# Four-stage graph network: two GAT layers, edge sum, HGT, mean aggregation

A Trainium2 kernel in raw Bass, and a series of changes to it. Each change is traced through the code, then its result is given.

The kernel keeps node features in SBUF as 50 tiles of 128 nodes and runs a chain of graph layers over 200,000 edges. Each engine's program is collected in `parts` and played out in one block, with semaphores as the only order between engines and also between dependent vector instructions. `node_pass` takes five tiles per group: vector prepares `hs`, tensor transposes it, scalar copies it to `hT`, tensor projects it, vector evacuates the result and sync stores it to a DRAM table. `edge_pass` gathers table rows for the edges, forms messages, sums them per destination tile on tensor and merges them into `ACC` on vector, with a running maximum in `MX` for the softmax layers. Between phases `meeting` gathers all engines, has gpsimd clear that phase's semaphores and releases the engines again.

## The inputs

The reference program's inputs, by name, type and shape:

~~~text
x: float32 [6250, 128]
src: int32 [200000]
dst: int32 [200000]
edge_attr_17: float32 [200000, 17]
edge_type_16: int32 [200000]
node_type_8: int32 [6250]
L0_gnn_W1: float32 [128, 128]
L0_gnn_att_src1: float32 [4, 32]
L0_gnn_att_dst1: float32 [4, 32]
L0_gnn_b1: float32 [128]
L0_gnn_W2: float32 [128, 128]
L0_gnn_att_src2: float32 [1, 128]
L0_gnn_att_dst2: float32 [1, 128]
L0_gnn_b2: float32 [128]
L1_gnn_W_src: float32 [128, 128]
L1_gnn_b_src: float32 [128]
L1_gnn_W_dst: float32 [128, 128]
L1_gnn_b_dst: float32 [128]
L1_gnn_W_edge: float32 [128, 17]
L1_gnn_b_edge: float32 [128]
L1_gnn_prelu_a: float32 []
L1_gnn_gamma: float32 [128]
L1_gnn_beta: float32 [128]
L2_gnn_k_weight: float32 [8, 128, 128]
L2_gnn_q_weight: float32 [8, 128, 128]
L2_gnn_v_weight: float32 [8, 128, 128]
L2_gnn_a_weight: float32 [8, 128, 128]
L2_gnn_relation_pri: float32 [16, 8]
L2_gnn_relation_att: float32 [16, 8, 16, 16]
L2_gnn_relation_msg: float32 [16, 8, 16, 16]
L2_gnn_skip: float32 [8, 8]
L3_gnn_W: float32 [128, 256]
L3_gnn_b: float32 [128]
~~~

## The kernel

This version passes the check below. Parts that the changes do not touch are left out, as marked.

~~~python
from contextlib import ExitStack
import numpy as np
import concourse.bass as bass
from concourse import mybir
ALU = mybir.AluOpType
ACT = mybir.ActivationFunctionType
AX = mybir.AxisListType
F32 = mybir.dt.float32
I32 = mybir.dt.int32
P = 128
N = 6250
E = 200000
D = 128
NODE_TILES = -(-N // P)
TAIL = N - (NODE_TILES - 1) * P
NT = NODE_TILES + 1
NP = NT * P
G = 2
EB = G * P
NB = -(-E // EB)
U = 4
V = U * G
STEPS = -(-(NB + NODE_TILES - 1) // (2 * U)) * (2 * U)
NI = STEPS // U
ST = 104
NST = STEPS // ST
assert NST * ST == STEPS and ST % U == 0 and ST <= P
IPT = ST // U
GT = 5
NG = NT // GT
TYPES = 8
RELS = 16
ATTRS = 17
BIG = 1.0e30
LN_EPS = 1e-5
PAD_DST = 1 << 20
ROW = 264
def build(nc, src_rows, dst_rows, etype_rows, attr_t, x, node_type, W1, att_src1, att_dst1, b1, W2, att_src2,
# ... lines 39 to 41 left out
    with ctx:
        def sb(name, shape, dt=F32):
            return ctx.enter_context(nc.sbuf_tensor(name, shape, dt))
        phase = {"ctx": ExitStack(), "sems": []}
        def sem(name):
            s = phase["ctx"].enter_context(nc.semaphore(name))
            phase["sems"].append(s)
            return s
        X = sb("X", [P, NT, D])
        Y = sb("Y", [P, NT, D])
        LK = sb("LK", [P, NT, D])
        ACC = sb("ACC", [P, NT * 136])
        MX = sb("MX", [P, NT, 8])
# ... lines 55 to 66 left out
        def carve(specs):
# ... lines 68 to 71 left out
            assert at <= 19640, at
            return found
        psum = [ctx.enter_context(nc.psum_tensor(f"ps{i}", [P, 1024], F32)) for i in range(4)]
        tab_132 = nc.dram_tensor("tab_gat1", [NP, 136], F32, kind="Internal").ap()
        tab_129 = nc.dram_tensor("tab_gat2", [NP, 130], F32, kind="Internal").ap()
        tab_sum = nc.dram_tensor("tab_sum", [NP, 128], F32, kind="Internal").ap()
        tab_rel = nc.dram_tensor("tab_rel", [NP * RELS, 264], F32, kind="Internal").ap()
        tab_mean = nc.dram_tensor("tab_mean", [NP, 129], F32, kind="Internal").ap()
        parts = {"sync": [], "gpsimd": [], "scalar": [], "vector": [], "tensor": []}
        def part(engine):
            def add(fn):
                parts[engine].append(fn)
                return fn
            return add
        def wait(e, s, v):
            if isinstance(v, int) and v <= 0:
                return
            e.wait_ge(s, v)
        def swdge_sem(name):
            return ctx.enter_context(nc.semaphore(name))
        s_met = ctx.enter_context(nc.semaphore("s_met"))
        s_cleared = ctx.enter_context(nc.semaphore("s_cleared"))
        met = [0]
        def move(e, to, of):
            return e.tensor_scalar(to, of, 1.0, None, ALU.mult)
        def meeting():
            met[0] += 1
            k, sems = met[0], phase["sems"]
            def other(e):
                e.sem_inc(s_met, 1)
                e.wait_ge(s_cleared, k)
            def clearing(e):
                e.wait_ge(s_met, (len(parts) - 1) * k)
                for s in sems:
                    e.sem_clear(s)
                e.sem_inc(s_cleared, 1)
            for eng in parts:
                parts[eng].append(clearing if eng == "gpsimd" else other)
            phase["ctx"].close()
            phase["ctx"], phase["sems"] = ExitStack(), []
        s_iota = sem("s_iota")
        s_const = sem("s_const")
        s_x = sem("s_x")
        @part("gpsimd")
        def _(e):
            e.iota(iota[:, :], pattern=[[1, P]], base=0, channel_multiplier=0,
                   allow_small_or_imprecise_dtypes=True).then_inc(s_iota, 1)
            e.iota(iota_p[:, :], pattern=[[0, 1]], base=0, channel_multiplier=1,
                   allow_small_or_imprecise_dtypes=True).then_inc(s_iota, 1)
            e.memset(ones[:, :], 1.0).then_inc(s_iota, 1)
        @part("vector")
        def _(e):
            e.wait_ge(s_iota, 3)
            e.tensor_scalar(ident[:, :], iota[:, :], iota_p[:, 0:1], None, ALU.is_equal).then_inc(s_const, 1)
            e.wait_ge(s_const, 1)
        @part("tensor")
        def _(e):
            e.wait_ge(s_const, 1)
        @part("sync")
        def _(e):
            e.dma_start(X[:, :, :], x).then_inc(s_x, 16)
            e.wait_ge(s_x, 16)
        w = carve([("first", NB), ("last", NB), ("cnt", 8), ("lt", NB), ("krow", STEPS), ("ge0", STEPS),
                   ("ge1", STEPS), ("upper", P), ("kcol", 8), ("bcol", NST), ("tcol", NST), ("bidx", NST),
                   ("thr", 2), ("rows", 3 * EB), ("rowsf", 3 * EB), ("c128", 1), ("brow", STEPS), ("fl", 2 * NB)])
        s_fl = sem("s_first_last")
        s_kio = sem("s_step_iota")
        vS = sem("v_steps")
        pS0 = sem("p_steps")
        s_rows = swdge_sem("s_step_rows")
        vR = sem("v_step_rows")
        pR0 = sem("p_step_rows")
        NTT = NODE_TILES
        flrow = w["fl"][0:1, :].rearrange("p (a b) -> p a b", a=2)
        @part("sync")
        def _(e, w=w):
            e.dma_start(flrow[:, 0, :].bitcast(I32), dst_rows[:, 0:1].rearrange("b o -> o b"),
                        allow_slow_non_contiguous=True).then_inc(s_fl, 16)
            e.dma_start(flrow[:, 1, :].bitcast(I32), dst_rows[:, EB - 1:EB].rearrange("b o -> o b"),
                        allow_slow_non_contiguous=True).then_inc(s_fl, 16)
        @part("gpsimd")
        def _(e, w=w):
            e.iota(w["krow"], pattern=[[1, STEPS]], base=0, channel_multiplier=0,
                   allow_small_or_imprecise_dtypes=True).then_inc(s_kio, 1)
            e.iota(w["kcol"][:, 0:NST], pattern=[[ST, NST]], base=0, channel_multiplier=1,
                   allow_small_or_imprecise_dtypes=True).then_inc(s_kio, 1)
# ... lines 158 to 160 left out
        def _(e, w=w):
            n = [0]
            def done(ins):
                n[0] += 1
                ins.then_inc(vS, 1)
                e.wait_ge(vS, n[0])
# ... lines 167 to 175 left out
            T = slice(0, NTT)
# ... lines 177 to 194 left out
            S = slice(0, ST)
# ... lines 196 to 249 left out
        def _(e, w=w):
            e.wait_ge(vS, 24)
            for j in range(NST):
                if j:
                    e.wait_ge(vR, 10 * (j - 1) + 4)
                for a, rows in enumerate((src_rows, dst_rows, etype_rows)):
                    e.indirect_dma_start(w["rows"][0:ST, a * EB:(a + 1) * EB].bitcast(I32), None, rows,
                                         bass.IndirectOffsetOnAxis(ap=w["bidx"][0:ST, j:j + 1].bitcast(I32), axis=0)
                                         ).then_inc(s_rows, 16)
# ... lines 259 to 261 left out
            def _(e):
                e.wait_ge(s_before, count)
                e.activation(ap, ap, ACT.Sqrt).then_inc(s, 1)
# ... lines 265 to 271 left out
                def done(ins):
                    n[0] += 1
                    ins.then_inc(vL, 1)
                    e.wait_ge(vL, n[0])
# ... lines 276 to 284 left out
        def node_pass(name, normed, width, weights, tab, tw, evac, evac_count, w):
            vH, pT, aT, pY, vE = (sem(f"{x}_{name}") for x in ("v_in", "p_turn", "a_turn", "p_proj", "v_out"))
            s_st = [sem(f"s_{name}_store{i}") for i in range(2)]
            hs = w["hs"].rearrange("p (a c) -> p a c", a=2)
            hT = w["hT"].rearrange("p (a c) -> p a c", a=2)
            ob = w["ob"].rearrange("p (a t c) -> p a t c", a=2, t=GT)
            wide = GT * D
            tab_v = tab.rearrange("(t p) c -> p t c", p=P)
            @part("vector")
            def _(e):
                with e.Fori(0, NG // 2) as i:
                    for par in range(2):
                        n = 2 * i + par
                        t = bass.ds(n * GT, GT)
                        o = hs[:, par, :].rearrange("p (t d) -> p t d", t=GT)
                        if normed:
                            e.scalar_tensor_tensor(o, Y[:, t, :], 0.0, rstd[:, t].unsqueeze(2).to_broadcast([P, GT, D]),
                                                   ALU.max, ALU.mult).then_inc(vH, 1)
                        else:
                            move(e, o, Y[:, t, :]).then_inc(vH, 1)
                        e.wait_ge(pY, n + 1)
                        e.wait_ge(s_st[par], 16 * i)
                        k = [0]
                        def done(ins):
                            k[0] += 1
                            ins.then_inc(vE, 1)
                            e.wait_ge(vE, evac_count * n + k[0])
                        evac(e, t, ob[:, par], done)
                        assert k[0] == evac_count
            @part("tensor")
            def _(e):
                with e.Fori(0, NG // 2) as i:
                    for par in range(2):
                        n = 2 * i + par
                        e.wait_ge(vH, n + 1)
                        for j in range(GT):
                            ins = e.transpose(psum[0][:, j * D:(j + 1) * D], hs[:, par, j * D:(j + 1) * D], ident[:, :])
                        ins.then_inc(pT, 1)
                        e.wait_ge(aT, n + 1)
# ... lines 324 to 329 left out
            def _(e):
                with e.Fori(0, NG // 2) as i:
                    for par in range(2):
                        n = 2 * i + par
                        e.wait_ge(pT, n + 1)
                        e.activation(hT[:, par, :], psum[0][:, 0:wide], ACT.Copy).then_inc(aT, 1)
            @part("sync")
            def _(e):
                with e.Fori(0, NG // 2) as i:
                    for par in range(2):
                        n = 2 * i + par
                        e.wait_ge(vE, evac_count * (n + 1))
                        e.dma_start(tab_v[:, bass.ds(n * GT, GT), :], ob[:, par, :, 0:tw]).then_inc(s_st[par], 16)
                for q in s_st:
                    e.wait_ge(q, 16 * (NG // 2))
        def proj(j0, j1, c0, c1):
            return psum[1 + j0 // 2][:, :].rearrange("p (j c) -> p j c", j=2)[:, 0:j1 - j0, c0:c1]
        PAIRS = [(0, 2), (2, 4), (4, 5)]
        def edge_pass(name, kind, H, C, tab, rw, idx, w, acc_w):
            soft = kind in ("gat", "hgt")
            GW = H * (C + 1) if soft else acc_w
            voff = D if kind == "hgt" else 0
            lw = {"gat": H, "hgt": D, "sum": D, "mean": 0}[kind]
            R = U * H
            acc = ACC[:, 0:NT * acc_w].rearrange("p (t c) -> p t c", c=acc_w)
            st = w["st"].bitcast(I32).rearrange("p (a v) -> p a v", a=2)
            g_ = w["g"].rearrange("p (a v c) -> p a v c", a=2, v=V)
            O = w["O"].rearrange("p (a v c) -> p a v c", a=2, v=V)
# ... lines 358 to 361 left out
            if lw:
                OT = w["OT"].rearrange("p (a v c) -> p a v c", a=2, v=V)
                pT, aT, pL = sem(f"p_{name}_turn"), sem(f"a_{name}_turn"), sem(f"p_{name}_lookup")
                psQ = psum[1][:, 0:V * lw].rearrange("p (v c) -> p v c", v=V)
            psS = psum[2][:, :].rearrange("p (u c) -> p u c", u=U)
            if soft:
                lo = w["lo"].rearrange("p (a c) -> p a c", a=2)
                dlr = w["dlr"].rearrange("p (a c) -> p a c", a=2)
                Rm = w["R"].rearrange("p (a v c) -> p a v c", a=2, v=V)
                pR, pB, pBb, vB, vC, vD, aX, vF, aW = (sem(f"{x}_{name}") for x in (
                    "p_rows", "p_cols", "p_cols_begun", "v_logits", "v_scans", "v_diff", "a_exp", "v_newmax", "a_scale"))
                psR = psum[3][:, 0:512].rearrange("p (a c) -> p a c", a=2)
                psB = psum[3][:, 512:512 + 3 * G * R].rearrange("p (a c) -> p a c", a=3)
                ne, fl, dr, fw, m, ml = (w[x] for x in ("ne", "fl", "dr", "fw", "m", "ml"))
                dif, ex, mk, mn, dd, ab, tmp = (w[x] for x in ("dif", "ex", "mk", "mn", "dd", "ab", "tmp"))
                CB, CC, CD, CF, CG = (2 if kind == "gat" else 2), 7, 2, 2 + 3 * U + 1, 1 + 2 * U
            elif kind == "sum":
                z = w["z"]
                rp, rn = w["rp"], w["rn"]
                Rm = w["R"].rearrange("p (a v c) -> p a v c", a=2, v=V)
# ... lines 382 to 384 left out
                CG = U
            else:
                CG = U
            out_w = GW + 2 * H if soft else acc_w
            def chunk(g, u):
                return g * U + u
            def act_idx(e, n, i, par):
                wait(e, s_row[par], 16 * V * i)
# ... lines 393 to 397 left out
            def act_exp(e, n, i, par):
                e.wait_ge(vD, CD * n + CD)
                e.activation(ex, dif, ACT.Exp).then_inc(aX, 1)
            def act_scale(e, n, i, par):
                e.wait_ge(vF, CF * n + CF)
                e.activation(ab, dd, ACT.Exp).then_inc(aW, 1)
            def act_relu(e, n, i, par):
                e.wait_ge(vZ, n + 1)
# ... lines 406 to 431 left out
            def pe_lookup(e, n, i, par):
# ... lines 433 to 437 left out
                else:
                    wait(e, vB, CB * n)
                for g in range(G):
                    for u in range(U):
                        v = chunk(g, u)
                        ins = e.matmul(psQ[:, v, :], OT[:, par, v, :],
                                       LK[:, bass.ds(ts[u], 1), 0:lw].rearrange("p t c -> p (t c)"),
                                       start=True, stop=kind != "sum")
                        if kind == "sum":
# ... lines 447 to 449 left out
            def pe_rows(e, n, i, par):
                e.wait_ge(vB, CB * n + CB)
                wait(e, vC, CC * n)
                for a, t in ((0, lo), (1, dlr)):
                    for g in range(G):
                        ins = e.transpose(psR[0:R, a, g * P:(g + 1) * P], t[:, par, g * R:(g + 1) * R], ident[:, :])
                ins.then_inc(pR, 1)
            def pe_cols(e, n, i, par):
                e.wait_ge(vC, CC * n + CC)
                wait(e, vD, CD * n)
                e.sem_inc(pBb, 1)
                for a, t in ((0, m), (1, ml), (2, ne[:, 1:EB + 1])):
                    for g in range(G):
                        ins = e.transpose(psB[:, a, g * R:(g + 1) * R], t[0:R, g * P:(g + 1) * P], ident[0:R, 0:R])
                ins.then_inc(pB, 1)
            def pe_scatter(e, n, i, par):
                if kind == "mean":
                    e.wait_ge(vA, n + 1)
                    e.wait_ge(s_row[par], 16 * V * (i + 1))
                else:
# ... lines 470 to 485 left out
            def dve_logits(e, n, i, par):
                e.wait_ge(s_row[par], 16 * V * (i + 1))
                e.wait_ge(pL, n + 1)
                if kind == "gat":
                    l3 = lo[:, par, :].rearrange("p (v h) -> p v h", h=H)
                    e.tensor_tensor(l3, g_[:, par, :, GW:GW + H], psQ, ALU.add).then_inc(vB, 1)
                    e.wait_ge(vB, CB * n + 1)
                    e.scalar_tensor_tensor(lo[:, par, :], lo[:, par, :], 0.2, lo[:, par, :],
                                           ALU.mult, ALU.max).then_inc(vB, 1)
                else:
                    pr = w["prod"].rearrange("p (v c) -> p v c", v=V)
                    e.tensor_tensor(pr, g_[:, par, :, 0:D], psQ, ALU.mult).then_inc(vB, 1)
                    e.wait_ge(vB, CB * n + 1)
                    e.tensor_reduce(lo[:, par, :], w["prod"].rearrange("p (q c) -> p q c", c=C), AX.X,
                                    ALU.add).then_inc(vB, 1)
            def dve_scans(e, n, i, par):
                c = [0]
                def done(ins):
                    c[0] += 1
                    ins.then_inc(vC, 1)
                    e.wait_ge(vC, CC * n + c[0])
                e.wait_ge(pR, n + 1)
                wait(e, pB, n)
                r = slice(0, R)
                done(e.tensor_copy(dr[r, :], psR[r, 1, :]))
# ... lines 511 to 518 left out
            def dve_diff(e, n, i, par):
                e.wait_ge(pB, n + 1)
                wait(e, aX, n)
                e.tensor_tensor(dif, lo[:, par, :], psB[:, 0, :], ALU.subtract).then_inc(vD, 1)
                o = Rm[:, par, :, GW:GW + 2 * H].rearrange("p v (q h) -> p q v h", q=2)
                e.tensor_copy(o, psB[:, 1:3, :].rearrange("p q (v h) -> p q v h", h=H)).then_inc(vD, 1)
            def dve_msg(e, n, i, par):
                if soft:
                    e.wait_ge(aX, n + 1)
                    x3 = ex.rearrange("p (v h) -> p v h", v=V).unsqueeze(3).to_broadcast([P, V, H, C + 1])
                    e.tensor_tensor(Rm[:, par, :, 0:GW].rearrange("p v (h c) -> p v h c", h=H),
# ... lines 530 to 541 left out
            def dve_newmax(e, n, i, par):
                c = [0]
                def done(ins):
                    c[0] += 1
                    ins.then_inc(vF, 1)
                    e.wait_ge(vF, CF * n + c[0])
                ts = load_values(e, tile_row, n, "tile", NT - 1)
                e.wait_ge(pS, n + 1)
                wait(e, aW, n)
                mk3 = mk.rearrange("p (u h) -> p u h", u=U)
                mn3 = mn.rearrange("p (u h) -> p u h", u=U)
                dd4 = dd.rearrange("p (q u h) -> p q u h", q=2, u=U)
                done(e.tensor_scalar(mk3, psS[:, :, GW + H:GW + 2 * H], -1.0, BIG, ALU.add, ALU.mult))
                done(e.tensor_tensor(mk3, mk3, psS[:, :, GW:GW + H], ALU.add))
                for u in range(U):
                    mx = MX[:, bass.ds(ts[u], 1), 0:H].rearrange("p t h -> p (t h)")
                    done(e.tensor_tensor(mn3[:, u, :], mx, mk3[:, u, :], ALU.max))
                    done(e.tensor_tensor(dd4[:, 0, u, :], mx, mn3[:, u, :], ALU.subtract))
                    done(move(e, mx, mn3[:, u, :]))
                done(e.tensor_tensor(dd4[:, 1], mk3, mn3, ALU.subtract))
                return ts
            def dve_merge(e, n, i, par, ts):
                c = [0]
                def done(ins):
                    c[0] += 1
                    ins.then_inc(vG, 1)
                    e.wait_ge(vG, CG * n + c[0])
                if soft:
                    e.wait_ge(aW, n + 1)
                    ab4 = ab.rearrange("p (q u h) -> p q u h", q=2, u=U)
                    t4 = tmp.rearrange("p (u h c) -> p u h c", u=U, h=H)
                    done(e.tensor_tensor(t4, psS[:, :, 0:GW].rearrange("p u (h c) -> p u h c", h=H),
                                         ab4[:, 1].unsqueeze(3).to_broadcast([P, U, H, C + 1]), ALU.mult))
                    for u in range(U):
                        a3 = acc[:, bass.ds(ts[u], 1), :].rearrange("p t (h c) -> p (t h) c", h=H)
                        done(e.tensor_tensor(a3, a3, ab4[:, 0, u].unsqueeze(2).to_broadcast([P, H, C + 1]), ALU.mult))
                        done(e.tensor_tensor(a3, a3, t4[:, u], ALU.add))
# ... lines 579 to 605 left out
            def _(e):
                if kind == "sum":
                    run(e, lambda *a: stage(e, sync_attr, 0, *a), 0)
            @part("gpsimd")
            def _(e):
                run(e, lambda *a: stage(e, pool_rows, 0, *a), 0)
# ... lines 612 to 653 left out
        LX = LS = LG = 0
        def edge_work(H, rw, C, soft, extra=()):
            GW = H * (C + 1)
            specs = [("st", 2 * V), ("g", 2 * V * rw), ("O", 2 * V * P), ("OT", 2 * V * P)]
            if soft:
                specs += [("R", 2 * V * (GW + 2 * H)), ("lo", 2 * V * H), ("dlr", 2 * V * H), ("ne", EB + 1),
                          ("fl", EB + 1), ("dr", EB), ("fw", EB), ("m", EB), ("ml", EB), ("dif", V * H),
                          ("ex", V * H), ("mk", U * H), ("mn", U * H), ("dd", 2 * U * H), ("ab", 2 * U * H),
                          ("tmp", U * GW)]
            return carve(specs + list(extra))
        def scan_ends(name, w):
            s = sem(f"v_{name}_ends")
            @part("vector")
            def _(e):
                e.memset(w["ne"], 1.0).then_inc(s, 1)
                e.wait_ge(s, 1)
        def gat_weights(name, Wm, Wt, a_s, a_d, H, w):
            C = D // H
            s_w, v_w_, p_w = sem(f"s_{name}_w"), sem(f"v_{name}_w"), sem(f"p_{name}_w")
            blk = w["blk"]
            @part("vector")
            def _(e):
                e.memset(blk[:, 0:2 * H], 0.0).then_inc(v_w_, 1)
                e.memset(w["ob"], 1.0).then_inc(v_w_, 1)
                e.wait_ge(v_w_, 2)
                e.wait_ge(p_w, 1)
                e.tensor_copy(w["W"][:, D:D + 2 * H], psum[0][:, 0:2 * H]).then_inc(v_w_, 1)
                e.wait_ge(v_w_, 3)
            @part("sync")
            def _(e):
                e.dma_start(w["W"][:, 0:D], Wm).then_inc(s_w, 16)
                e.dma_start(w["Wt"], Wt).then_inc(s_w, 16)
                e.wait_ge(v_w_, 1)
                for k, att in enumerate((a_s, a_d)):
                    for h in range(H):
                        e.dma_start(blk[h * C:(h + 1) * C, k * H + h:k * H + h + 1],
                                    att[h:h + 1, :].rearrange("a c -> c a"),
                                    allow_slow_non_contiguous=True).then_inc(s_w, 16)
                e.wait_ge(s_w, 16 * (2 + 2 * H))
            @part("tensor")
            def _(e):
                e.wait_ge(s_w, 16 * (2 + 2 * H))
                e.matmul(psum[0][:, 0:2 * H], w["Wt"], blk[:, 0:2 * H], start=True, stop=True).then_inc(p_w, 1)
                e.wait_ge(v_w_, 3)
        def gat_layer(name, normed, Wm, Wt, a_s, a_d, H, tab):
            C = D // H
            GW = H * (C + 1)
            TW = GW + H
            w = carve([("hs", 2 * GT * D), ("hT", 2 * GT * D), ("ob", 2 * GT * TW), ("W", D + 2 * H), ("Wt", D),
                       ("blk", 2 * H), ("sl", GT * H)])
            gat_weights(name, Wm, Wt, a_s, a_d, H, w)
            acc = ACC[:, 0:NT * GW].rearrange("p (t c) -> p t c", c=GW)
            def evac(e, t, ob, done):
                for a, b in PAIRS:
                    for j in range(a, b):
                        done(e.tensor_copy(ob[:, j, 0:GW].rearrange("p (h c) -> p h c", h=H)[:, :, 0:C],
                                           proj(j, j + 1, 0, D)[:, 0, :].rearrange("p (h c) -> p h c", h=H)
                                           if j % 2 == 0 else
                                           proj(j - 1, j + 1, 0, D)[:, 1, :].rearrange("p (h c) -> p h c", h=H)))
                    done(e.tensor_copy(ob[:, a:b, GW:TW], proj(a, b, D, D + H)))
                    done(e.tensor_copy(w["sl"].rearrange("p (t h) -> p t h", t=GT)[:, a:b],
                                       proj(a, b, D + H, D + 2 * H)))
                sl = w["sl"].rearrange("p (t h) -> p t h", t=GT)
                done(move(e, LK[:, t, 0:H], sl))
                done(e.tensor_tensor(sl, sl, ob[:, :, GW:TW], ALU.add))
                done(e.scalar_tensor_tensor(MX[:, t, 0:H], sl, 0.2, sl, ALU.mult, ALU.max))
                done(move(e, acc[:, t, :], ob[:, :, 0:GW]))
            node_pass(name, normed, D + 2 * H, w["W"], tab, TW, evac, GT + 2 * 3 + 4, w)
            meeting()
            we = edge_work(H, TW, C, True)
            scan_ends(name, we)
            edge_pass(name, "gat", H, C, tab, TW, src_c, we, GW)
            meeting()
        def chain(name):
            s = sem(f"v_{name}")
            n = [0]
            def begin(e):
                def done(ins):
                    n[0] += 1
                    ins.then_inc(s, 1)
                    e.wait_ge(s, n[0])
                return done
            return s, begin
        meeting()
        layer_norm("l0")
# ... lines 739 to 744 left out
        def _(e, w=w):
            e.dma_start(w["b1"], b1.partition_broadcast(P)).then_inc(s_b1, 16)
            e.wait_ge(s_b1, 16)
        @part("vector")
        def _(e, w=w):
            done = c_neg(e)
            H, C = 4, 32
# ... lines 752 to 764 left out
        def _(e, w=w):
            e.wait_ge(s_neg, 5)
            e.activation(LK[:, :, :], LK[:, :, :], ACT.Exp).then_inc(a_elu, 1)
        meeting()
        gat_layer("gat2", False, W2, W2_t, att_src2, att_dst2, 1, tab_129)
# ... lines 770 to 774 left out
        def _(e, w=w):
            e.dma_start(w2_["b2"], b2.partition_broadcast(P)).then_inc(s_b2, 16)
            e.wait_ge(s_b2, 16)
# ... lines 778 to 801 left out
        def _(e, w=w):
            e.dma_start(w["W"][:, 0:D], w_src_t).then_inc(s_w1, 16)
            e.dma_start(w["W"][:, D:2 * D], w_dst_t).then_inc(s_w1, 16)
            for k, b in enumerate((b_src, b_dst, b_edge)):
                e.dma_start(w["bias"][:, k * D:(k + 1) * D], b.partition_broadcast(P)).then_inc(s_w1, 16)
            e.wait_ge(s_w1, 80)
        @part("tensor")
        def _(e, w=w):
            e.wait_ge(s_w1, 80)
        @part("vector")
        def _(e, w=w):
            done = c_w1(e)
            e.wait_ge(s_w1, 80)
            b = w["bias"]
            done(e.tensor_tensor(b[:, 0:D], b[:, 0:D], b[:, D:2 * D], ALU.add))
            done(e.tensor_tensor(b[:, 0:D], b[:, 0:D], b[:, 2 * D:3 * D], ALU.add))
        def evac_pair(w, ones_col):
            def evac(e, t, ob, done):
                for a, b in PAIRS:
                    done(e.tensor_copy(ob[:, a:b, 0:D], proj(a, b, 0, D)))
                    done(e.tensor_tensor(w["ev"].rearrange("p (t c) -> p t c", t=GT)[:, a:b], proj(a, b, D, 2 * D),
                                         w["bias"][:, 0:D].unsqueeze(1).to_broadcast([P, b - a, D]), ALU.add))
                done(move(e, LK[:, t, :], w["ev"].rearrange("p (t c) -> p t c", t=GT)))
            return evac
        w["ev"] = work[:, 12000:12000 + GT * D]
        node_pass("l1", True, 2 * D, w["W"], tab_sum, D, evac_pair(w, False), 7, w)
        meeting()
        w = edge_work(1, D, D, False, [("z", V * D), ("rp", V * D), ("rn", V * D), ("R", 2 * V * D),
                                       ("attr", 2 * U * EB), ("w_edge", D), ("neg_a", 1)])
        s_we = sem("s_l1_we")
        s_we_v, c_we = chain("l1_nega")
        @part("sync")
        def _(e, w=w):
            e.dma_start(w["w_edge"][0:ATTRS, :], w_edge_t).then_inc(s_we, 16)
            e.dma_start(w["neg_a"], prelu_a.partition_broadcast(P)).then_inc(s_we, 16)
            e.wait_ge(s_we, 32)
        @part("tensor")
        def _(e, w=w):
            e.wait_ge(s_we, 32)
        @part("vector")
        def _(e, w=w):
            done = c_we(e)
            e.wait_ge(s_we, 32)
            done(e.tensor_scalar(w["neg_a"], w["neg_a"], -1.0, None, ALU.mult))
            done(e.memset(ACC[:, 0:NT * D], 0.0))
        edge_pass("l1", "sum", 1, D, tab_sum, D, src_c, w, D)
# ... lines 848 to 854 left out
        def _(e, w=w):
            for k, (t, b) in enumerate((("gamma", gamma), ("beta", beta), ("a", prelu_a))):
                e.dma_start(w[t], b.partition_broadcast(P)).then_inc(s_bn, 16)
            e.wait_ge(s_bn, 48)
# ... lines 859 to 881 left out
        def _(e, w=w):
            e.wait_ge(s_bnv, 1)
            e.matmul(psum[0][:, 0:D], ones[:, :], w["part"], start=True, stop=True).then_inc(p_bn, 1)
            e.wait_ge(s_bnv, 5)
            e.matmul(psum[1][:, 0:D], ones[:, :], w["part2"], start=True, stop=False)
            e.matmul(psum[1][:, 0:D], ones[0:TAIL, :], LK[0:TAIL, NODE_TILES - 1, :],
                     start=False, stop=True).then_inc(p_bn, 1)
        meeting()
        HH, HC = 8, 16
# ... lines 891 to 894 left out
        RW = RELS * ROW
        OBW = 17 * 8 + D
# ... lines 897 to 903 left out
        HW_N = 3 + 1 + 2 * HH + 1
# ... lines 905 to 917 left out
        def _(e, w=w):
            e.wait_ge(s_hw, 16 * HW_N)
        @part("vector")
        def _(e, w=w):
            done = c_hw(e)
            done(e.memset(w["bd"], 0.0))
            done(e.memset(w["ob"], 1.0))
            e.wait_ge(s_hw, 16 * HW_N)
            done(e.tensor_scalar(w["prib"], w["prib"], float(D) ** -0.5, None, ALU.mult))
            done(e.tensor_tensor(bd[:, 0].rearrange("p r (h c) -> p (r h) c", h=HH),
                                 bd[:, 0].rearrange("p r (h c) -> p (r h) c", h=HH),
                                 w["prib"].unsqueeze(2).to_broadcast([P, RELS * HH, HC]), ALU.mult))
            done(e.tensor_copy(ntb, ntb.bitcast(I32)))
        vN, pN, aN, vM, pP, aK, pQ2, vK, pRl, vRl, aRl = (sem(f"{x}_hgt") for x in (
            "v_in", "p_turn", "a_turn", "v_mask", "p_typed", "a_kv", "p_typed_use", "v_q", "p_rel", "v_rel", "a_rel"))
        s_ob = [sem(f"s_hgt_store{i}") for i in range(2)]
        tabr = tab_rel.rearrange("(t p r) c -> t p (r c)", p=P, r=RELS)
        RB = RELS // 4
        JR = GT * RB
        @part("vector")
        def _(e, w=w):
            with e.Fori(0, NG) as n:
                t = bass.ds(n * GT, GT)
                wait_n(e, pN, n)
                e.scalar_tensor_tensor(w["hs"].rearrange("p (t d) -> p t d", t=GT), Y[:, t, :], 0.0,
                                       rstd[:, t].unsqueeze(2).to_broadcast([P, GT, D]),
                                       ALU.max, ALU.mult).then_inc(vN, 1)
                e.wait_ge(aN, n + 1)
                hm = w["hm"].rearrange("p (a c) -> p a c", a=2)
                for ty in range(TYPES):
                    e.wait_ge(pP, n * TYPES + max(ty - 1, 0))
                    e.scalar_tensor_tensor(hm[:, ty % 2, :], ntb[:, bass.ds(n * (GT * D), GT * D)], float(ty),
                                           w["hT"], ALU.is_equal, ALU.mult).then_inc(vM, 1)
                e.wait_ge(pP, n * TYPES + TYPES)
                move(e, LK[:, t, :], psum[3][:, 0:GT * D].rearrange("p (t c) -> p t c", t=GT)).then_inc(vK, 1)
                for j in range(GT):
                    for rb in range(RB):
                        e.wait_ge(pRl, 2 * JR * n + 2 * (j * RB + rb) + 2)
                        if rb == 0:
                            wait_ob(e, n, j)
                        o = hob4(j)[:, rb * 4:rb * 4 + 4, D:D + 17 * HH].rearrange(
                            "p r (h c) -> p r h c", h=HH)[:, :, :, 0:HC]
                        for r in range(4):
                            ins = e.tensor_copy(o[:, r], psum[0][:, 512 + r * D:512 + (r + 1) * D].rearrange(
                                "p (h c) -> p h c", h=HH))
                        ins.then_inc(vRl, 1)
        def wait_n(e, s, v):
            e.wait_ge(s, v)
        def hob4(j):
            return hob[:, j % 2]
        def wait_ob(e, n, j):
            per = (GT + 1 - j % 2) // 2
            e.wait_ge(s_ob[j % 2], (n * per + j // 2) * 16)
        @part("tensor")
        def _(e, w=w):
# ... lines 973 to 975 left out
            with e.Fori(0, NG) as n:
# ... lines 977 to 982 left out
                e.wait_ge(aK, 2 * n)
                e.wait_ge(vK, n)
                for ty in range(TYPES):
                    e.wait_ge(vM, n * TYPES + ty + 1)
# ... lines 987 to 1023 left out
        def _(e, w=w):
            with e.Fori(0, NG) as n:
                for j in range(GT):
                    e.wait_ge(vRl, JR * n + (j + 1) * RB)
                    e.wait_ge(aRl, JR * n + (j + 1) * RB)
                    e.dma_start(tabr[bass.ds(n * GT + j, 1)].rearrange("t p c -> p (t c)"),
                                hob4(j).rearrange("p r c -> p (r c)")).then_inc(s_ob[j % 2], 16)
            e.wait_ge(s_ob[0], 16 * 3 * NG)
            e.wait_ge(s_ob[1], 16 * 2 * NG)
# ... lines 1033 to 1037 left out
        def _(e, w=w):
            done = c_hz(e)
            done(e.memset(ACC[:, :], 0.0))
            done(e.memset(MX[:, :, :], -BIG))
# ... lines 1042 to 1052 left out
        def _(e, w=w):
            e.dma_start(wa, a_w.rearrange("t i o -> i t o")).then_inc(s_sk, 16)
            e.dma_start(w["sk"], skip.rearrange("t h -> (t h)").partition_broadcast(P)).then_inc(s_sk, 16)
            e.dma_start(w["nti"].bitcast(I32), node_type.rearrange("(t p) -> p t", p=P),
                        allow_slow_non_contiguous=True).then_inc(s_sk, 16)
            e.wait_ge(s_tv, 4)
            e.dma_start(ntb.bitcast(I32), node_type.partition_broadcast(P)).then_inc(s_sk, 16)
            e.wait_ge(s_sk, 64)
        @part("tensor")
        def _(e, w=w):
            e.wait_ge(s_sk, 64)
        @part("scalar")
        def _(e, w=w):
            e.wait_ge(s_sk, 64)
            e.activation(w["sk"], w["sk"], ACT.Exp, scale=-1.0).then_inc(a_sk, 1)
        @part("vector")
        def _(e, w=w):
            done = c_tv(e)
            a4 = ACC[:, 0:NT * HH * (HC + 1)].rearrange("p (t h c) -> p t h c", h=HH, c=HC + 1)
            rd = w["rden"].rearrange("p (t h) -> p t h", h=HH)
            done(e.tensor_scalar(rd.unsqueeze(3), a4[:, :, :, HC:HC + 1], 1e-30, None, ALU.max))
            done(e.reciprocal(rd, rd))
            done(e.tensor_tensor(Y[:, :, :].rearrange("p t (h c) -> p t h c", h=HH), a4[:, :, :, 0:HC],
# ... lines 1076 to 1078 left out
            e.wait_ge(s_sk, 64)
            done(e.tensor_scalar(w["sk"], w["sk"], 1.0, None, ALU.add))
            done(e.reciprocal(w["sk"], w["sk"]))
            done(e.tensor_copy(w["ntc"], w["nti"].bitcast(I32)))
# ... lines 1083 to 1085 left out
            for ty in range(TYPES):
                done(e.tensor_scalar(w["oht"], w["ntc"], float(ty), None, ALU.is_equal))
                done(e.tensor_tensor(gt, w["oht"].unsqueeze(2).to_broadcast([P, NT, HH]),
                                     sk[:, ty:ty + 1, :].to_broadcast([P, NT, HH]), ALU.mult))
                done(e.tensor_tensor(w["gate"], w["gate"], w["gt"], ALU.add))
            hm = w["hm"].rearrange("p (a c) -> p a c", a=2)
            gate = w["gate"].rearrange("p (t h) -> p t h", h=HH)
            with e.Fori(0, NG) as n:
                t = bass.ds(n * GT, GT)
                move(e, w["hs"].rearrange("p (t d) -> p t d", t=GT), Y[:, t, :]).then_inc(vn2, 1)
                e.wait_ge(an2, n + 1)
                for ty in range(TYPES):
                    e.wait_ge(pp2, n * TYPES + max(ty - 1, 0))
                    e.scalar_tensor_tensor(hm[:, ty % 2, :], ntb[:, bass.ds(n * (GT * D), GT * D)], float(ty),
                                           w["hT"], ALU.is_equal, ALU.mult).then_inc(vm2, 1)
                e.wait_ge(pp2, n * TYPES + TYPES)
                for h in range(HH):
                    e.wait_ge(vn2, n + 1)
                    ins = e.tensor_tensor(Y[:, t, h * HC:(h + 1) * HC],
                                          psum[1][:, 0:GT * D].rearrange("p (t c) -> p t c", t=GT)[
# ... lines 1106 to 1111 left out
        def _(e, w=w):
            hm = w["hm"].rearrange("p (a c) -> p a c", a=2)
            with e.Fori(0, NG) as n:
                e.wait_ge(vn2, n + 1)
                for j in range(GT):
                    ins = e.transpose(psum[0][:, j * D:(j + 1) * D], w["hs"][:, j * D:(j + 1) * D], ident[:, :])
# ... lines 1118 to 1126 left out
        def _(e, w=w):
            with e.Fori(0, NG) as n:
                e.wait_ge(pn2, n + 1)
                e.activation(w["hT"], psum[0][:, 0:GT * D], ACT.Copy).then_inc(an2, 1)
# ... lines 1131 to 1137 left out
        def _(e, w=w):
            e.dma_start(w["W"][:, 0:D], W3_t[D:2 * D, :]).then_inc(s_w3, 16)
            e.dma_start(w["W"][:, D:2 * D], W3_t[0:D, :]).then_inc(s_w3, 16)
            e.dma_start(w["bias"], b3.partition_broadcast(P)).then_inc(s_w3, 16)
            e.wait_ge(s_w3, 48)
        @part("tensor")
        def _(e, w=w):
            e.wait_ge(s_w3, 48)
        @part("vector")
        def _(e, w=w):
            done = c_w3(e)
            e.wait_ge(s_w3, 48)
            done(e.memset(w["ob"], 1.0))
# ... lines 1151 to 1155 left out
        def _(e, w=w):
            done = c_mz(e)
            done(e.memset(ACC[:, :], 0.0))
# ... lines 1159 to 1164 left out
        def _(e, w=w):
            done = c_fin(e)
            a3 = ACC[:, 0:NT * (D + 1)].rearrange("p (t c) -> p t c", c=D + 1)
            cnt = w["cnt"].unsqueeze(2)
            done(e.tensor_scalar(cnt, a3[:, :, D:D + 1], 1.0, None, ALU.max))
            done(e.reciprocal(w["cnt"], w["cnt"]))
            done(e.tensor_tensor(Y[:, :, :], a3[:, :, 0:D], cnt.to_broadcast([P, NT, D]), ALU.mult))
            done(e.tensor_tensor(Y[:, :, :], Y[:, :, :], LK[:, :, :], ALU.add))
            done(e.tensor_tensor(X[:, :, :], X[:, :, :], Y[:, :, :], ALU.add))
        @part("sync")
        def _(e, w=w):
            e.wait_ge(s_fin, 5)
            full = (NODE_TILES - 1) * P
            e.dma_start(out[0:full, :].rearrange("(t p) d -> p t d", p=P), X[:, 0:NODE_TILES - 1, :]
                        ).then_inc(s_out, 16)
            e.dma_start(out[full:N, :], X[0:TAIL, NODE_TILES - 1, :]).then_inc(s_out, 16)
            e.wait_ge(s_out, 32)
        block = ctx.enter_context(nc.Block())
        @block.sync
        def _(e):
            for f in parts["sync"]:
                f(e)
        @block.gpsimd
        def _(e):
            for f in parts["gpsimd"]:
                f(e)
        @block.scalar
        def _(e):
            for f in parts["scalar"]:
                f(e)
        @block.vector
        def _(e):
            for f in parts["vector"]:
                f(e)
        @block.tensor
        def _(e):
            for f in parts["tensor"]:
                f(e)
def kernel(**inputs):
    from concourse import bacc
    from concourse.bass_utils import run_bass_kernel_spmd
    a = {k: np.asarray(v) for k, v in inputs.items()}
    def filled(v, rows, fill):
        return np.concatenate([v, np.full((rows - v.shape[0],) + v.shape[1:], fill, v.dtype)])
    arrays = {
        "src_rows": filled(a["src"], NB * EB, 0).reshape(NB, EB),
        "dst_rows": filled(a["dst"], NB * EB, PAD_DST).reshape(NB, EB),
        "etype_rows": filled(a["edge_type_16"], NB * EB, 0).reshape(NB, EB),
        "attr_t": np.ascontiguousarray(filled(a["edge_attr_17"], NB * EB, 0).T),
        "x": np.ascontiguousarray(filled(a["x"], NP, 0).reshape(NT, P, D).transpose(1, 0, 2)),
        "node_type": filled(a["node_type_8"], NP, 0),
        "W1": a["L0_gnn_W1"], "att_src1": a["L0_gnn_att_src1"], "att_dst1": a["L0_gnn_att_dst1"],
        "b1": a["L0_gnn_b1"], "W2": a["L0_gnn_W2"], "att_src2": a["L0_gnn_att_src2"],
        "att_dst2": a["L0_gnn_att_dst2"], "b2": a["L0_gnn_b2"],
        "w_src_t": np.ascontiguousarray(a["L1_gnn_W_src"].T), "b_src": a["L1_gnn_b_src"],
        "w_dst_t": np.ascontiguousarray(a["L1_gnn_W_dst"].T), "b_dst": a["L1_gnn_b_dst"],
        "w_edge_t": np.ascontiguousarray(a["L1_gnn_W_edge"].T), "b_edge": a["L1_gnn_b_edge"],
        "prelu_a": a["L1_gnn_prelu_a"].reshape(1), "gamma": a["L1_gnn_gamma"], "beta": a["L1_gnn_beta"],
        "k_w": a["L2_gnn_k_weight"], "q_w": a["L2_gnn_q_weight"], "v_w": a["L2_gnn_v_weight"],
        "a_w": a["L2_gnn_a_weight"], "pri": a["L2_gnn_relation_pri"], "rel_att": a["L2_gnn_relation_att"],
        "rel_msg": a["L2_gnn_relation_msg"], "skip": a["L2_gnn_skip"],
        "W3_t": np.ascontiguousarray(a["L3_gnn_W"].T), "b3": a["L3_gnn_b"],
        "W1_t": np.ascontiguousarray(a["L0_gnn_W1"].T), "W2_t": np.ascontiguousarray(a["L0_gnn_W2"].T),
    }
    nc = bacc.Bacc("TRN2", target_bir_lowering=False, num_devices=1)
    args = {}
    for name, v in arrays.items():
        args[name] = nc.dram_tensor(f"in_{name}", v.shape, mybir.dt.from_np(v.dtype), kind="ExternalInput").ap()
    out = nc.dram_tensor("out_x", (N, D), F32, kind="ExternalOutput").ap()
# ... lines 1234 to 1237 left out
~~~

## The check

Each version is built for the chip and then run in the instruction-level simulator with its race detector on. The run must end, and the outputs must be finite and agree with the reference within bounds. A version can fail by a data race (a PSUM bank conflict among them), a semaphore race, a deadlock, NaN or inf, wrong values, a read of memory that it has not written, or a refusal by the build. The simulator fills memory that was never written with NaN and refuses most reads of bytes that still belong to an earlier tile.

## Change 1, to the kernel above

~~~diff
--- before.py
+++ after.py
@@ -674,11 +674,12 @@
             @part("vector")
             def _(e):
                 e.memset(blk[:, 0:2 * H], 0.0).then_inc(v_w_, 1)
-                e.memset(w["ob"], 1.0).then_inc(v_w_, 1)
-                e.wait_ge(v_w_, 2)
+                for par in range(2):
+                    e.memset(w["ob"], 1.0).then_inc(v_w_, 1)
+                e.wait_ge(v_w_, 3)
                 e.wait_ge(p_w, 1)
                 e.tensor_copy(w["W"][:, D:D + 2 * H], psum[0][:, 0:2 * H]).then_inc(v_w_, 1)
-                e.wait_ge(v_w_, 3)
+                e.wait_ge(v_w_, 4)
             @part("sync")
             def _(e):
                 e.dma_start(w["W"][:, 0:D], Wm).then_inc(s_w, 16)
@@ -694,7 +695,7 @@
             def _(e):
                 e.wait_ge(s_w, 16 * (2 + 2 * H))
                 e.matmul(psum[0][:, 0:2 * H], w["Wt"], blk[:, 0:2 * H], start=True, stop=True).then_inc(p_w, 1)
-                e.wait_ge(v_w_, 3)
+                e.wait_ge(v_w_, 4)
         def gat_layer(name, normed, Wm, Wt, a_s, a_d, H, tab):
             C = D // H
             GW = H * (C + 1)
~~~

In `gat_weights` the memset of `w["ob"]` is issued twice in a loop, and the later vector waits and the last tensor wait on `v_w_` each rise by one. Two things are to be checked: whether the two memsets of `w["ob"]` are ordered as the race detector requires, and whether every wait on `v_w_` covers the writes that its engine goes on to use.

For the first layer H is 4, so TW is 136 and `w["ob"]` has 2 * 5 * 136 = 1360 columns. Both trips of `for par in range(2):` write all of them, because `par` does not enter the operand. The first trip raises `v_w_`, yet vector's first wait on it, `e.wait_ge(v_w_, 3)`, stands after both trips.

The detector takes two accesses to the same bytes on one engine as ordered when a wait that covers the earlier one separates them, which is why the `done` helpers wait after every instruction. The memset of `blk` needs no such wait, since `blk` is a separate entry of the `carve` list. The second memset of `w["ob"]` is a write after an unordered write: a data race. On a chip nothing would be harmed, as both memsets store 1.0.

The counts themselves close. `blk` gives one, the two memsets two, the `tensor_copy` into `w["W"]` one: four in all. The vector wait for 3 needs every memset, and the waits for 4 on vector and tensor need the copy as well. The race stands regardless.

Verdict: it fails with a data race.

Result: the version failed with a data race.

~~~text
RaceCondition: Single-core race (core 0)
WRITE(work) without proper synchronization with prior op WRITE(work) which is DVE instruction #114, but this WRITE is only synchronized with DVE instructions through #112.
Prior Instruction I-2230 : DVE Memset out=[dt.float32@work_set+2560:[[19640, 128], [1, 1360]]] mode=Const constant=1065353216  update:S[v_gat1_w]++1
Current Instruction I-2231 : DVE Memset out=[dt.float32@work_set+2560:[[19640, 128], [1, 1360]]] mode=Const constant=1065353216  update:S[v_gat1_w]++1
~~~

## Change 2, to the kernel above

~~~diff
--- before.py
+++ after.py
@@ -129,7 +129,7 @@
             e.wait_ge(s_const, 1)
         @part("sync")
         def _(e):
-            e.dma_start(X[:, :, :], x).then_inc(s_x, 16)
+            e.dma_start(X[:, :, :], x.rearrange("(t p) d -> p t d", p=P)).then_inc(s_x, 16)
             e.wait_ge(s_x, 16)
         w = carve([("first", NB), ("last", NB), ("cnt", 8), ("lt", NB), ("krow", STEPS), ("ge0", STEPS),
                    ("ge1", STEPS), ("upper", P), ("kcol", 8), ("bcol", NST), ("tcol", NST), ("bidx", NST),
@@ -301,7 +301,7 @@
                             e.scalar_tensor_tensor(o, Y[:, t, :], 0.0, rstd[:, t].unsqueeze(2).to_broadcast([P, GT, D]),
                                                    ALU.max, ALU.mult).then_inc(vH, 1)
                         else:
-                            move(e, o, Y[:, t, :]).then_inc(vH, 1)
+                            e.tensor_copy(o, Y[:, t, :]).then_inc(vH, 1)
                         e.wait_ge(pY, n + 1)
                         e.wait_ge(s_st[par], 16 * i)
                         k = [0]
@@ -368,8 +368,8 @@
                 lo = w["lo"].rearrange("p (a c) -> p a c", a=2)
                 dlr = w["dlr"].rearrange("p (a c) -> p a c", a=2)
                 Rm = w["R"].rearrange("p (a v c) -> p a v c", a=2, v=V)
-                pR, pB, pBb, vB, vC, vD, aX, vF, aW = (sem(f"{x}_{name}") for x in (
-                    "p_rows", "p_cols", "p_cols_begun", "v_logits", "v_scans", "v_diff", "a_exp", "v_newmax", "a_scale"))
+                pR, pB, vB, vC, vD, aX, vF, aW = (sem(f"{x}_{name}") for x in (
+                    "p_rows", "p_cols", "v_logits", "v_scans", "v_diff", "a_exp", "v_newmax", "a_scale"))
                 psR = psum[3][:, 0:512].rearrange("p (a c) -> p a c", a=2)
                 psB = psum[3][:, 512:512 + 3 * G * R].rearrange("p (a c) -> p a c", a=3)
                 ne, fl, dr, fw, m, ml = (w[x] for x in ("ne", "fl", "dr", "fw", "m", "ml"))
@@ -457,7 +457,6 @@
             def pe_cols(e, n, i, par):
                 e.wait_ge(vC, CC * n + CC)
                 wait(e, vD, CD * n)
-                e.sem_inc(pBb, 1)
                 for a, t in ((0, m), (1, ml), (2, ne[:, 1:EB + 1])):
                     for g in range(G):
                         ins = e.transpose(psB[:, a, g * R:(g + 1) * R], t[0:R, g * P:(g + 1) * P], ident[0:R, 0:R])
@@ -557,7 +556,7 @@
                     mx = MX[:, bass.ds(ts[u], 1), 0:H].rearrange("p t h -> p (t h)")
                     done(e.tensor_tensor(mn3[:, u, :], mx, mk3[:, u, :], ALU.max))
                     done(e.tensor_tensor(dd4[:, 0, u, :], mx, mn3[:, u, :], ALU.subtract))
-                    done(move(e, mx, mn3[:, u, :]))
+                    done(e.tensor_copy(mx, mn3[:, u, :]))
                 done(e.tensor_tensor(dd4[:, 1], mk3, mn3, ALU.subtract))
                 return ts
             def dve_merge(e, n, i, par, ts):
@@ -714,10 +713,10 @@
                     done(e.tensor_copy(w["sl"].rearrange("p (t h) -> p t h", t=GT)[:, a:b],
                                        proj(a, b, D + H, D + 2 * H)))
                 sl = w["sl"].rearrange("p (t h) -> p t h", t=GT)
-                done(move(e, LK[:, t, 0:H], sl))
+                done(e.tensor_copy(LK[:, t, 0:H], sl))
                 done(e.tensor_tensor(sl, sl, ob[:, :, GW:TW], ALU.add))
                 done(e.scalar_tensor_tensor(MX[:, t, 0:H], sl, 0.2, sl, ALU.mult, ALU.max))
-                done(move(e, acc[:, t, :], ob[:, :, 0:GW]))
+                done(e.tensor_copy(acc[:, t, :], ob[:, :, 0:GW]))
             node_pass(name, normed, D + 2 * H, w["W"], tab, TW, evac, GT + 2 * 3 + 4, w)
             meeting()
             we = edge_work(H, TW, C, True)
@@ -949,7 +948,7 @@
                     e.scalar_tensor_tensor(hm[:, ty % 2, :], ntb[:, bass.ds(n * (GT * D), GT * D)], float(ty),
                                            w["hT"], ALU.is_equal, ALU.mult).then_inc(vM, 1)
                 e.wait_ge(pP, n * TYPES + TYPES)
-                move(e, LK[:, t, :], psum[3][:, 0:GT * D].rearrange("p (t c) -> p t c", t=GT)).then_inc(vK, 1)
+                e.tensor_copy(LK[:, t, :], psum[3][:, 0:GT * D].rearrange("p (t c) -> p t c", t=GT)).then_inc(vK, 1)
                 for j in range(GT):
                     for rb in range(RB):
                         e.wait_ge(pRl, 2 * JR * n + 2 * (j * RB + rb) + 2)
@@ -1092,7 +1091,7 @@
             gate = w["gate"].rearrange("p (t h) -> p t h", h=HH)
             with e.Fori(0, NG) as n:
                 t = bass.ds(n * GT, GT)
-                move(e, w["hs"].rearrange("p (t d) -> p t d", t=GT), Y[:, t, :]).then_inc(vn2, 1)
+                e.tensor_copy(w["hs"].rearrange("p (t d) -> p t d", t=GT), Y[:, t, :]).then_inc(vn2, 1)
                 e.wait_ge(an2, n + 1)
                 for ty in range(TYPES):
                     e.wait_ge(pp2, n * TYPES + max(ty - 1, 0))
@@ -1211,7 +1210,7 @@
         "dst_rows": filled(a["dst"], NB * EB, PAD_DST).reshape(NB, EB),
         "etype_rows": filled(a["edge_type_16"], NB * EB, 0).reshape(NB, EB),
         "attr_t": np.ascontiguousarray(filled(a["edge_attr_17"], NB * EB, 0).T),
-        "x": np.ascontiguousarray(filled(a["x"], NP, 0).reshape(NT, P, D).transpose(1, 0, 2)),
+        "x": filled(a["x"], NP, 0),
         "node_type": filled(a["node_type_8"], NP, 0),
         "W1": a["L0_gnn_W1"], "att_src1": a["L0_gnn_att_src1"], "att_dst1": a["L0_gnn_att_dst1"],
         "b1": a["L0_gnn_b1"], "W2": a["L0_gnn_W2"], "att_src2": a["L0_gnn_att_src2"],
~~~

The change loads `X` from an untransposed `x` through a rearranged access pattern, replaces most `move` calls with `tensor_copy`, and drops the semaphore `pBb` with its increment in `pe_cols`. Two things are to be checked: whether the rearranged `x` gives each partition and tile of `X` its own node row, and whether no wait in `edge_pass` depends on `pBb`.

`x` is [6400, 128], and `x.rearrange("(t p) d -> p t d", p=P)` splits row r into 128t + p. `X[p, t, :]` takes row 128t + p, the split that the store to `out` uses, and the shape is 128 by 50 by 128 on both sides. The zero rows 6250 to 6399 land in partitions 106 to 127 of tile 48 and in tile 49. `e.wait_ge(s_x, 16)` waits for the full count.

Eight names now unpack eight strings. `pe_cols` reads `m` and `ml` after `e.wait_ge(vC, CC * n + CC)`, and the next trip's `dve_scans` has `wait(e, pB, n)` ahead of its first write. `psB` is rewritten after `wait(e, vD, CD * n)` and read after `e.wait_ge(pB, n + 1)`. `pB` rides on the last of six transposes; the Trainium skill's TensorE page has matmuls complete in program order, so it covers all six. No printed line waits on `pBb`, which was raised ahead of them and vouched for none.

The six new copies move fp32 to fp32, equal to a multiply by 1.0, and each keeps its one increment. `move` stays defined for `evac_pair`.

Verdict: it passes the check.

Result: the version passed the check.

## Change 3, on top of change 2

This one passes the check and is taken as given; later changes start from it.

~~~diff
--- before.py
+++ after.py
@@ -92,8 +92,6 @@
         s_met = ctx.enter_context(nc.semaphore("s_met"))
         s_cleared = ctx.enter_context(nc.semaphore("s_cleared"))
         met = [0]
-        def move(e, to, of):
-            return e.tensor_scalar(to, of, 1.0, None, ALU.mult)
         def meeting():
             met[0] += 1
             k, sems = met[0], phase["sems"]
@@ -820,7 +818,7 @@
                     done(e.tensor_copy(ob[:, a:b, 0:D], proj(a, b, 0, D)))
                     done(e.tensor_tensor(w["ev"].rearrange("p (t c) -> p t c", t=GT)[:, a:b], proj(a, b, D, 2 * D),
                                          w["bias"][:, 0:D].unsqueeze(1).to_broadcast([P, b - a, D]), ALU.add))
-                done(move(e, LK[:, t, :], w["ev"].rearrange("p (t c) -> p t c", t=GT)))
+                done(e.tensor_copy(LK[:, t, :], w["ev"].rearrange("p (t c) -> p t c", t=GT)))
             return evac
         w["ev"] = work[:, 12000:12000 + GT * D]
         node_pass("l1", True, 2 * D, w["W"], tab_sum, D, evac_pair(w, False), 7, w)
~~~

## Change 4, on top of change 3

~~~diff
--- before.py
+++ after.py
@@ -671,11 +671,12 @@
             @part("vector")
             def _(e):
                 e.memset(blk[:, 0:2 * H], 0.0).then_inc(v_w_, 1)
-                e.memset(w["ob"], 1.0).then_inc(v_w_, 1)
-                e.wait_ge(v_w_, 2)
+                for par in range(2):
+                    e.memset(w["ob"], 1.0).then_inc(v_w_, 1)
+                e.wait_ge(v_w_, 3)
                 e.wait_ge(p_w, 1)
                 e.tensor_copy(w["W"][:, D:D + 2 * H], psum[0][:, 0:2 * H]).then_inc(v_w_, 1)
-                e.wait_ge(v_w_, 3)
+                e.wait_ge(v_w_, 4)
             @part("sync")
             def _(e):
                 e.dma_start(w["W"][:, 0:D], Wm).then_inc(s_w, 16)
~~~

In `gat_weights` the memset of `w["ob"]` is issued twice in a loop, and the vector part's later waits on `v_w_` rise to 3 and 4. Two things are to be checked: whether the two memsets of `w["ob"]` are ordered as the race detector requires, and whether the tensor part's closing wait on `v_w_` holds it until the `tensor_copy` into `w["W"]` has landed.

`w["ob"]` is one entry of the `carve` list, 2 * GT * TW columns, which is 1360 for the first layer. `for par in range(2):` fills it twice, and `par` selects no half, so the second memset writes the bytes of the first. Between them stands no wait; `e.wait_ge(v_w_, 3)` comes after the loop. The detector asks for a wait between two such writes even on one engine, as the `done` helpers supply elsewhere. The second memset is thus unordered against the first, a data race. A chip would lose nothing here, since both store 1.0.

`v_w_` now collects four counts: one from `blk`, two from the memsets, one from the `tensor_copy` into `w["W"]`. The tensor part still closes with `e.wait_ge(v_w_, 3)`, which the three memsets satisfy, so that wait no longer covers the copy. What holds tensor is `e.wait_ge(vH, n + 1)` in `node_pass`: vector raises `vH` only after its own `e.wait_ge(v_w_, 4)`. The short wait leaves `w["W"]` ordered, and the version fails at the memsets, which are issued ahead of the copy.

Verdict: it fails with a data race.

Result: the version failed with a data race.

~~~text
RaceCondition: Single-core race (core 0)
WRITE(work) without proper synchronization with prior op WRITE(work) which is DVE instruction #114, but this WRITE is only synchronized with DVE instructions through #112.
Prior Instruction I-2227 : DVE Memset out=[dt.float32@work_set+2560:[[19640, 128], [1, 1360]]] mode=Const constant=1065353216  update:S[v_gat1_w]++1
Current Instruction I-2228 : DVE Memset out=[dt.float32@work_set+2560:[[19640, 128], [1, 1360]]] mode=Const constant=1065353216  update:S[v_gat1_w]++1
~~~
